# A change to a kernel

A Trainium2 kernel in Tile for eight cores. Each change is traced through the code before it is run; then its result is given, and at the end why.

## The inputs

From the reference program:

~~~python
kernel_name = 'mk_seq_preln_d1_jaxref_r8_e18716'
~~~

The reference program's inputs, by name, type and shape, before any split over the cores:

~~~text
L0_attn_x: bfloat16 [4, 512, 256]
L0_attn_Wqk: bfloat16 [256, 256]
L0_attn_bqk: bfloat16 [256]
L0_attn_Wv: bfloat16 [256, 256]
L0_attn_bv: bfloat16 [256]
L0_attn_Wu: bfloat16 [256, 256]
L0_attn_bu: bfloat16 [256]
L0_attn_Wo: bfloat16 [256, 256]
L0_attn_bo: bfloat16 [256]
L0_attn_ln_g: bfloat16 [256]
L0_attn_ln_b: bfloat16 [256]
L0_ffn_gate_kernel: bfloat16 [256, 8]
L0_ffn_w0_kernel: bfloat16 [8, 256, 512]
L0_ffn_w1_kernel: bfloat16 [8, 256, 512]
L0_ffn_wo_kernel: bfloat16 [8, 512, 256]
~~~

## The kernel

This version passes the check below. Lines that stand in the diff are not repeated here, as marked.

~~~python
# ... lines 1 to 4 stand in the diff
from concourse.libnrt import (
    PhysicalAddress,
    get_dma_mask_from_physical,
    logical_to_physical_core_id,
# ... lines 9 to 18 stand in the diff
def kernel(tc, ins, outs):
    nc = tc.nc
# ... lines 21 to 341 stand in the diff
~~~

## The check

Each version is built for the chip and then run in the instruction-level simulator with its race detector on. The run must end, and the outputs must be finite and agree with the reference within bounds. A version can fail by a data race, a semaphore race, a deadlock, NaN or inf, wrong values, a read of memory that it has not written, or a refusal by the build. The simulator fills memory that was never written with NaN and refuses most reads of bytes that still belong to an earlier tile. Tile gives a tile its slot at its first write; tiles of one tag take their slots in the order in which the code first writes them, while other ready work may be reordered; a deadlock over slots is found when the kernel is built.

## Change 1, to the kernel above

~~~diff
--- before.py
+++ after.py
@@ -1,4 +1,5 @@
 import numpy as np
+import ml_dtypes
 import concourse.bass as bass
 import concourse.tile as tile
 from concourse import mybir
@@ -9,10 +10,14 @@
 )
 F32 = mybir.dt.float32
 BF16 = mybir.dt.bfloat16
+I32 = mybir.dt.int32
 ALU = mybir.AluOpType
 ACT = mybir.ActivationFunctionType
-POOL = mybir.EngineType.Pool
+AX = mybir.AxisListType
+ENG = mybir.EngineType
+POOL = ENG.Pool
 NE = 8
+CAP = 96
 EPS = 1e-5
 def input_shard_spec():
     return {"L0_attn_x": (("core_a", "core_b"), "hbm", None)}
@@ -21,321 +26,568 @@
     out = outs[0]
     x_d = ins["L0_attn_x"][0]
     p = np.arange(128)
-    ident_np = np.eye(128, dtype=np.float32)
-    bd_np = 0.5 * (p[:, None] // 16 == p[None, :] // 16).astype(np.float32)
-    const_d = nc.inline_tensor(np.concatenate([ident_np, bd_np], axis=1), name="consts")
+    ident_np = np.eye(128)
+    bd_np = 0.5 * (p[:, None] // 16 == p[None, :] // 16)
+    rank_np = 2.0 * (p[:, None] < p[None, :]) + np.eye(128)
+    odd_np = np.broadcast_to(2.0 * np.arange(CAP) + 1.0, (128, CAP))
+    const_np = np.concatenate([ident_np, bd_np, rank_np, odd_np], axis=1).astype(ml_dtypes.bfloat16)
+    const_d = nc.inline_tensor(const_np, name="consts")
     from contextlib import ExitStack
     with ExitStack() as ctx:
         cp = ctx.enter_context(tc.sbuf_pool(name="const", bufs=1))
         wp = ctx.enter_context(tc.sbuf_pool(name="work", bufs=1))
-        hp = ctx.enter_context(tc.sbuf_pool(name="hbuf", bufs=3))
+        hp = ctx.enter_context(tc.sbuf_pool(name="hbuf", bufs=2))
         psA = ctx.enter_context(tc.psum_pool(name="psA", bufs=1))
+        def bank(i, name, dt=F32, cols=512):
+            return psA.tile([128, cols], dt, name=name, tag=f"b{i}")
+        recv = ctx.enter_context(tc.sbuf_pool(name="recv", bufs=1))
+        kv_mine = recv.tile([128, 2, 128], F32, name="kv_mine")
+        kv_other = recv.tile([128, 2, 128], F32, name="kv_other")
+        res = recv.tile([128, 2, 256], BF16, name="res")
+        gath = recv.tile([128, 7, 2, 256], BF16, name="gath")
+        ctx.enter_context(
+            tc.manual_schedule(engines={ENG.PE, ENG.Activation, ENG.DVE, ENG.Pool, ENG.SP})
+        )
+        cc = ctx.enter_context(
+            tc.collective(replica_groups=[list(range(8))], shared_outs=[kv_other[:], gath[:]], sems=8)
+        )
+        s_kv, s_out = cc.sems[0], cc.sems[1:]
         x_sb = wp.tile([128, 2, 256], BF16, name="x_sb")
         nc.sync.dma_start(out=x_sb[:], in_=x_d.rearrange("(t p) d -> p t d", p=128))
-        cst = cp.tile([128, 256], F32, name="cst")
+        cst = cp.tile([128, 384 + CAP], BF16, name="cst")
         nc.scalar.dma_start(out=cst[:], in_=const_d[:, :])
-        wkv = cp.tile([128, 2, 768], BF16, name="wkv")
-        for i, nm in enumerate(("Wqk", "Wv", "Wu")):
-            nc.sync.dma_start(
-                out=wkv[:, :, i * 256 : (i + 1) * 256],
-                in_=ins["L0_attn_" + nm][:].rearrange("(c p) m -> p c m", p=128),
-            )
-        brow = cp.tile([1, 1024], BF16, name="brow")
-        for i, nm in enumerate(("bqk", "bv", "bu", "bo")):
-            nc.scalar.dma_start(
-                out=brow[:, i * 256 : (i + 1) * 256], in_=ins["L0_attn_" + nm][:].unsqueeze(0)
-            )
-        gb = cp.tile([128, 2, 2], BF16, name="gb")
-        nc.scalar.dma_start(
-            out=gb[:, 0, :], in_=ins["L0_attn_ln_g"][:].rearrange("(c p) -> p c", p=128)
-        )
-        nc.scalar.dma_start(
-            out=gb[:, 1, :], in_=ins["L0_attn_ln_b"][:].rearrange("(c p) -> p c", p=128)
-        )
+        ident, mask, rnk, odd = cst[:, 0:128], cst[:, 128:256], cst[:, 256:384], cst[:, 384:]
+        brow = cp.tile([1, 6, 256], BF16, name="brow")
+        def load_row(i, nm):
+            nc.scalar.dma_start(out=brow[:, i, :], in_=ins["L0_attn_" + nm][:].unsqueeze(0))
+        wqv = cp.tile([128, 2, 512], BF16, name="wqv")
+        wu = cp.tile([128, 2, 256], BF16, name="wu")
         wo = cp.tile([128, 2, 256], BF16, name="wo")
+        gk = cp.tile([128, 2, 8], BF16, name="gk")
+        wr = lambda nm: ins["L0_attn_" + nm][:].rearrange("(c p) m -> p c m", p=128)
+        nc.sync.dma_start(out=wqv[:, :, 0:256], in_=wr("Wqk"))
+        nc.scalar.dma_start(out=wqv[:, :, 256:512], in_=wr("Wv"))
+        load_row(0, "bqk")
+        load_row(1, "bv")
+        nc.sync.dma_start(out=wo[:], in_=wr("Wo"))
+        nc.sync.dma_start(out=wu[:], in_=wr("Wu"))
         nc.sync.dma_start(
-            out=wo[:], in_=ins["L0_attn_Wo"][:].rearrange("(c p) m -> p c m", p=128)
-        )
-        gk = cp.tile([128, 2, 8], BF16, name="gk")
-        nc.scalar.dma_start(
             out=gk[:], in_=ins["L0_ffn_gate_kernel"][:].rearrange("(c p) e -> p c e", p=128)
         )
+        load_row(2, "bu")
+        load_row(3, "bo")
+        load_row(4, "ln_g")
+        load_row(5, "ln_b")
         w0 = [cp.tile([128, 2, 512], BF16, name=f"w0_{e}") for e in range(NE)]
         w1 = [cp.tile([128, 2, 512], BF16, name=f"w1_{e}") for e in range(NE)]
         w2 = [cp.tile([128, 4, 256], BF16, name=f"w2_{e}") for e in range(NE)]
-        for e in range(NE):
-            nc.sync.dma_start(
-                out=w0[e][:], in_=ins["L0_ffn_w0_kernel"][e].rearrange("(c p) m -> p c m", p=128)
-            )
-            nc.sync.dma_start(
-                out=w1[e][:], in_=ins["L0_ffn_w1_kernel"][e].rearrange("(c p) m -> p c m", p=128)
-            )
-            nc.sync.dma_start(
-                out=w2[e][:], in_=ins["L0_ffn_wo_kernel"][e].rearrange("(c p) m -> p c m", p=128)
-            )
-        ident = cp.tile([128, 128], BF16, name="ident")
-        nc.gpsimd.tensor_copy(ident[:], cst[:, 0:128])
-        mask = cst[:, 128:256]
+        def load_expert(e):
+            for w, nm in ((w0, "w0"), (w1, "w1"), (w2, "wo")):
+                nc.sync.dma_start(
+                    out=w[e][:],
+                    in_=ins[f"L0_ffn_{nm}_kernel"][e].rearrange("(c p) m -> p c m", p=128),
+                )
+        for e in range(3):
+            load_expert(e)
         ones = cp.tile([128, 256], BF16, name="ones")
         nc.vector.memset(ones[:], 1.0)
-        twos = cp.tile([1, 128], BF16, name="twos")
+        j256 = cp.tile([128, 128], BF16, name="j256")
+        nc.vector.memset(j256[:], 1.0 / 256.0)
+        twos = cp.tile([128, 128], BF16, name="twos")
         nc.vector.memset(twos[:], 2.0)
         mhalf = cp.tile([128, 2], F32, name="mhalf")
         nc.vector.memset(mhalf[:], -0.5)
-        kv_mine = wp.tile([128, 2, 128], BF16, name="kv_mine")
-        kv_other = wp.tile([128, 2, 128], BF16, name="kv_other")
-        res = wp.tile([128, 2, 256], BF16, name="res")
-        gath = wp.tile([128, 8, 2, 256], BF16, name="gath")
-        nc.gpsimd.memset(gath[:], 0.0)
-        def layernorm(src, dst, nm):
-            mv = wp.tile([128, 2, 2], F32, name=f"mv{nm}")
-            rs = wp.tile([128, 2], F32, name=f"rs{nm}")
-            for t in range(2):
-                st = wp.tile([128, 6], F32, name=f"st{nm}{t}")
-                nc.vector.bn_stats(out=st[:], in_=src[:, t, :])
-                nc.vector.bn_aggr(out=mv[:, t, :], in_=st[:])
+        warm = wp.tile([128, 1], F32, name="warm")
+        nc.scalar.activation(warm[:], ones[:, 0:1], ACT.Exp)
+        pw = bank(7, "pw")
+        for i in range(12):
+            nc.tensor.matmul(pw[:, 0:256], ones[:, 0:128], ones[:], start=True, stop=True)
+        def stats(src, mv, nm, t):
+            st = wp.tile([128, 6], F32, name=f"st{nm}{t}")
+            nc.vector.bn_stats(out=st[:], in_=src[:, t, :])
+            nc.vector.bn_aggr(out=mv[:, t, :], in_=st[:])
+        def rstd(mv, rs):
             nc.vector.tensor_scalar(out=rs[:], in0=mv[:, :, 1], scalar1=EPS, scalar2=None, op0=ALU.add)
             nc.gpsimd.tensor_tensor(out=rs[:], in0=rs[:], in1=mhalf[:], op=ALU.pow)
+        def normalise(src, dst, mv, rs):
             for t in range(2):
                 nc.vector.tensor_scalar(
                     out=dst[:, t, :], in0=src[:, t, :], scalar1=mv[:, t, 0:1], scalar2=rs[:, t : t + 1],
                     op0=ALU.subtract, op1=ALU.mult,
                 )
-        def transpose_to(src, dst, nm):
-            pt = psA.tile([128, 2, 256], BF16, name="pt" + nm, tag="pt")
+        xn = wp.tile([128, 2, 256], BF16, name="xn")
+        mv1 = wp.tile([128, 2, 2], F32, name="mv1")
+        rs1 = wp.tile([128, 2], F32, name="rs1")
+        for t in range(2):
+            stats(x_sb, mv1, "a", t)
+        rstd(mv1, rs1)
+        nc.gpsimd.memset(gath[:], 0.0)
+        normalise(x_sb, xn, mv1, rs1)
+        xT = wp.tile([128, 2, 256], BF16, name="xT")
+        pxr = bank(2, "pxr", BF16, 1024)
+        pxT = pxr[:, 0:512].rearrange("p (c n) -> p c n", c=2)
+        for c in range(2):
+            for t in range(2):
+                nc.tensor.transpose(
+                    pxT[:, c, t * 128 : (t + 1) * 128], x_sb[:, t, c * 128 : (c + 1) * 128], ident
+                )
+        nc.scalar.activation(xT[:], pxT, ACT.Copy)
+        xnT = wp.tile([128, 2, 256], BF16, name="xnT")
+        pnr = bank(3, "pnr", BF16, 1024)
+        pxn = pnr[:, 0:512].rearrange("p (c n) -> p c n", c=2)
+        for t in range(2):
+            for c in range(2):
+                nc.tensor.transpose(
+                    pxn[:, c, t * 128 : (t + 1) * 128], xn[:, t, c * 128 : (c + 1) * 128], ident
+                )
+        nc.vector.tensor_copy(xnT[:, 0, :], pxn[:, 0, :])
+        nc.scalar.activation(xnT[:, 1, :], pxn[:, 1, :], ACT.Copy)
+        k_sb = wp.tile([128, 2, 256], BF16, name="k_sb")
+        v_sb = wp.tile([128, 2, 256], BF16, name="v_sb")
+        pkv = [bank(4 + t, f"pkv{t}") for t in range(2)]
+        for t in range(2):
+            nc.tensor.matmul(
+                pkv[t][:], ones[0:1, 0:128], brow[0:1, 0:2, :].rearrange("o r d -> o (r d)"),
+                start=True, stop=False,
+            )
+            for c in range(2):
+                nc.tensor.matmul(
+                    pkv[t][:], xnT[:, c, t * 128 : (t + 1) * 128], wqv[:, c, :],
+                    start=False, stop=(c == 1),
+                )
+        for t in range(2):
+            ex = wp.tile([128, 256], F32, name=f"ex{t}")
+            th = wp.tile([128, 256], F32, name=f"th{t}")
+            nc.scalar.activation(ex[:], pkv[t][:, 0:256], ACT.Exp)
+            nc.scalar.activation(th[:], pkv[t][:, 256:512], ACT.Tanh, scale=0.5)
+            nc.vector.tensor_scalar(
+                out=ex[:], in0=ex[:], scalar1=1.0, scalar2=-1.0, op0=ALU.min, op1=ALU.add
+            )
+            nc.vector.tensor_tensor(out=k_sb[:, t, :], in0=pkv[t][:, 0:256], in1=ex[:], op=ALU.max)
+            nc.vector.scalar_tensor_tensor(
+                out=v_sb[:, t, :], in0=th[:], scalar=1.0, in1=pkv[t][:, 256:512],
+                op0=ALU.add, op1=ALU.mult,
+            )
+        pq = bank(7, "pq")
+        pu = bank(1, "pu")
+        def proj(ps, w, off, r):
+            for g in range(2):
+                cs = slice(g * 256, (g + 1) * 256)
+                nc.tensor.matmul(
+                    ps[:, cs], brow[0:1, r, g * 128 : (g + 1) * 128], ones[0:1, 0:256],
+                    start=True, stop=False,
+                )
+                for c in range(2):
+                    nc.tensor.matmul(
+                        ps[:, cs], w[:, c, off + g * 128 : off + (g + 1) * 128], xnT[:, c, :],
+                        start=False, stop=(c == 1),
+                    )
+        proj(pq, wqv, 0, 0)
+        pk2 = bank(6, "pk2")
+        for t in range(2):
+            for g in range(2):
+                nc.tensor.matmul(
+                    pk2[:, t * 256 + g * 128 : t * 256 + (g + 1) * 128],
+                    k_sb[:, t, g * 128 : (g + 1) * 128],
+                    v_sb[:, t, g * 128 : (g + 1) * 128], start=True, stop=True,
+                )
+        proj(pu, wu, 0, 2)
+        kv1 = wp.tile([128, 2, 128], F32, name="kv1")
+        nc.vector.tensor_tensor(
+            out=kv1[:], in0=pk2[:, 0:256].rearrange("p (g m) -> p g m", g=2),
+            in1=mask.unsqueeze(1).to_broadcast([128, 2, 128]), op=ALU.mult,
+        )
+        kv2 = wp.tile([128, 2, 128], F32, name="kv2")
+        nc.vector.tensor_tensor(
+            out=kv2[:], in0=pk2[:, 256:512].rearrange("p (g m) -> p g m", g=2),
+            in1=mask.unsqueeze(1).to_broadcast([128, 2, 128]), op=ALU.mult,
+        )
+        nc.vector.tensor_tensor(out=kv_mine[:], in0=kv1[:], in1=kv2[:], op=ALU.add)
+        for arm in tc.SwitchCoreId([POOL], n=128):
+            me = arm.pa.phys
+            pa = PhysicalAddress.from_phys(me ^ 1)
+            cc.remote_dma(
+                kv_other[:], kv_mine[:], remote_sem=s_kv, pid=pa.pnc, routing_id=pa.rid,
+                dma_engine_mask=get_dma_mask_from_physical(me, me ^ 1),
+            )
+        for e in range(3, NE):
+            for w in (w0, w1, w2):
+                nc.vector.memset(w[e][0:1, 0, 0:2], 0.0)
+        for e in range(3, NE):
+            load_expert(e)
+        cc.wait_inc(s_kv, 16, acquire=[kv_other[:]])
+        eq = wp.tile([128, 512], F32, name="eq")
+        nc.scalar.activation(eq[:], pq[:], ACT.Exp)
+        qT = wp.tile([128, 2, 256], BF16, name="qT")
+        fl = lambda a: a.rearrange("p a b -> p (a b)")
+        nc.vector.tensor_scalar(
+            out=eq[:], in0=eq[:], scalar1=1.0, scalar2=-1.0, op0=ALU.min, op1=ALU.add
+        )
+        nc.vector.tensor_tensor(out=fl(qT[:]), in0=pq[:], in1=eq[:], op=ALU.max)
+        tu = wp.tile([128, 512], F32, name="tu")
+        u2 = wp.tile([128, 2, 256], F32, name="u2")
+        nc.scalar.activation(tu[:], pu[:], ACT.Tanh, scale=0.5)
+        nc.vector.scalar_tensor_tensor(
+            out=fl(u2[:]), in0=tu[:], scalar=1.0, in1=pu[:], op0=ALU.add, op1=ALU.mult
+        )
+        nc.scalar.activation(warm[:], ones[:, 0:1], ACT.Silu)
+        pgc = bank(0, "pgc")
+        for i in range(3):
+            for c in range(2):
+                j = i * 2 + c
+                nc.tensor.matmul(
+                    pgc[:, j : j + 1], brow[0:1, 3 + i, c * 128 : (c + 1) * 128], ones[0:1, 0:1],
+                    start=True, stop=True,
+                )
+        for c in range(2):
+            nc.tensor.matmul(pgc[:, 8:16], j256[:], gk[:, c, :], start=(c == 0), stop=(c == 1))
+        cols = wp.tile([128, 16], F32, name="cols")
+        nc.scalar.activation(cols[:], pgc[:, 0:16], ACT.Copy)
+        bocol = wp.tile([128, 2], BF16, name="bocol")
+        nc.gpsimd.tensor_copy(bocol[:], cols[:, 0:2])
+        gkc = wp.tile([128, 2, 8], F32, name="gkc")
+        gkh = wp.tile([128, 2, 2, 8], BF16, name="gkh")
+        def split(src, dst):
+            nc.gpsimd.tensor_copy(dst[:, 0], src[:])
+            nc.gpsimd.tensor_tensor(out=dst[:, 1], in0=src[:], in1=dst[:, 0], op=ALU.subtract)
+        nc.gpsimd.tensor_tensor(
+            out=gkc[:], in0=gk[:], in1=cols[:, 8:16].unsqueeze(1).to_broadcast([128, 2, 8]), op=ALU.subtract
+        )
+        split(gkc, gkh)
+        woT = wp.tile([128, 2, 256], BF16, name="woT")
+        pwr = bank(2, "pwr", BF16, 1024)
+        pwT = pwr[:, 0:512].rearrange("p (c n) -> p c n", c=2)
+        for c in range(2):
+            for g in range(2):
+                nc.tensor.transpose(
+                    pwT[:, c, g * 128 : (g + 1) * 128], wo[:, g, c * 128 : (c + 1) * 128], ident
+                )
+        nc.scalar.activation(woT[:], pwT, ACT.Copy)
+        pG = bank(3, "pG")
+        for g in range(2):
+            n = 0
+            for c in range(2):
+                for hl in range(2):
+                    nc.tensor.matmul(
+                        pG[:, g * 8 : (g + 1) * 8], woT[:, c, g * 128 : (g + 1) * 128], gkh[:, hl, c, :],
+                        start=(n == 0), stop=(n == 3),
+                    )
+                    n += 1
+        Gf = wp.tile([128, 2, 8], F32, name="Gf")
+        nc.scalar.activation(fl(Gf[:]), pG[:, 0:16], ACT.Copy)
+        Gh = wp.tile([128, 2, 2, 8], BF16, name="Gh")
+        split(Gf, Gh)
+        ug = wp.tile([128, 2, 256], F32, name="ug")
+        ub = wp.tile([128, 2, 256], BF16, name="ub")
+        for g in range(2):
+            nc.vector.tensor_scalar(
+                out=ub[:, g, :], in0=u2[:, g, :], scalar1=cols[:, 4 + g : 5 + g], scalar2=0.5,
+                op0=ALU.mult, op1=ALU.mult,
+            )
+        for g in range(2):
+            nc.vector.tensor_scalar(
+                out=ug[:, g, :], in0=u2[:, g, :], scalar1=cols[:, 2 + g : 3 + g], scalar2=8.0,
+                op0=ALU.mult, op1=ALU.mult,
+            )
+        xb = wp.tile([128, 2, 256], F32, name="xb")
+        pb = bank(4, "pb")
+        plx = bank(3, "plx")
+        for t in range(2):
+            tk = slice(t * 128, (t + 1) * 128)
+            ps = pb[:, t * 256 : (t + 1) * 256]
+            nc.tensor.matmul(ps, ones[0:1, 0:128], brow[0:1, 3, :], start=True, stop=False)
+            for g in range(2):
+                nc.tensor.matmul(ps, ub[:, g, tk], wo[:, g, :], start=False, stop=(g == 1))
+        nc.vector.tensor_tensor(out=fl(xb[:]), in0=pb[:], in1=fl(x_sb[:]), op=ALU.add)
+        for t in range(2):
+            tk = slice(t * 128, (t + 1) * 128)
+            terms = []
+            for c in range(2):
+                for hl in range(2):
+                    terms.append((xT[:, c, tk], gkh[:, hl, c, :]))
+                    terms.append((bocol[:, c : c + 1].to_broadcast([128, 128]), gkh[:, hl, c, :]))
+                    terms.append((ub[:, c, tk], Gh[:, hl, c, :]))
+            for n, (a, b) in enumerate(terms):
+                nc.tensor.matmul(
+                    plx[:, t * 8 : (t + 1) * 8], a, b, start=(n == 0), stop=(n == len(terms) - 1)
+                )
+        lgx = wp.tile([128, 2, 8], F32, name="lgx")
+        nc.scalar.activation(fl(lgx[:]), plx[:, 0:16], ACT.Copy)
+        KVc = wp.tile([128, 2, 256], BF16, name="KVc")
+        kvs = wp.tile([128, 2, 128], F32, name="kvs")
+        ks = wp.tile([128, 2], F32, name="ks")
+        for g in range(2):
+            nc.vector.scalar_tensor_tensor(
+                out=kvs[:, g, :], in0=kv_other[:, g, :], scalar=1.0, in1=kv_mine[:, g, :],
+                op0=ALU.mult, op1=ALU.add, accum_out=ks[:, g : g + 1],
+            )
+        nc.vector.tensor_scalar(
+            out=ks[:], in0=ks[:], scalar1=-1.0 / 256.0, scalar2=None, op0=ALU.mult
+        )
+        for g in range(2):
+            own, oth = slice(g * 128, (g + 1) * 128), slice((1 - g) * 128, (2 - g) * 128)
+            nc.vector.tensor_scalar(
+                out=KVc[:, g, own], in0=kvs[:, g, :], scalar1=ks[:, g : g + 1], scalar2=None, op0=ALU.add
+            )
+            nc.vector.tensor_scalar(
+                out=KVc[:, g, oth], in0=ones[:, 0:128], scalar1=ks[:, g : g + 1], scalar2=None, op0=ALU.mult
+            )
+        po = bank(6, "po")
+        for g in range(2):
+            for h in range(2):
+                nc.tensor.matmul(
+                    po[:, g * 256 : (g + 1) * 256], KVc[:, h, g * 128 : (g + 1) * 128], qT[:, h, :],
+                    start=(h == 0), stop=(h == 1),
+                )
+        ssq = wp.tile([128, 2], F32, name="ssq")
+        rs16 = wp.tile([128, 2], F32, name="rs16")
+        pot = bank(5, "pot")
+        for t in range(2):
+            tk = slice(t * 128, (t + 1) * 128)
+            ps = pot[:, t * 256 : (t + 1) * 256]
+            for g in range(2):
+                nc.tensor.matmul(ps, qT[:, g, tk], KVc[:, g, :], start=(g == 0), stop=(g == 1))
+            junk = wp.tile([128, 256], F32, name=f"junk{t}")
+            nc.scalar.activation(junk[:], ps, ACT.Square, accum_out=ssq[:, t : t + 1])
+        w_ = wp.tile([128, 2, 256], BF16, name="w_")
+        for g in range(2):
+            nc.vector.tensor_tensor(
+                out=w_[:, g, :], in0=po[:, g * 256 : (g + 1) * 256], in1=ug[:, g, :], op=ALU.mult
+            )
+        nc.vector.tensor_scalar(
+            out=rs16[:], in0=ssq[:], scalar1=256.0 * EPS, scalar2=None, op0=ALU.add
+        )
+        nc.gpsimd.tensor_tensor(out=rs16[:], in0=rs16[:], in1=mhalf[:], op=ALU.pow)
+        plg = bank(0, "plg")
+        py1 = bank(7, "py1")
+        for t in range(2):
+            tk = slice(t * 128, (t + 1) * 128)
+            n = 0
+            for g in range(2):
+                for hl in range(2):
+                    nc.tensor.matmul(
+                        plg[:, t * 8 : (t + 1) * 8], w_[:, g, tk], Gh[:, hl, g, :],
+                        start=(n == 0), stop=(n == 3),
+                    )
+                    n += 1
+        for t in range(2):
+            tk = slice(t * 128, (t + 1) * 128)
+            for g in range(2):
+                nc.tensor.matmul(
+                    py1[:, t * 256 : (t + 1) * 256], w_[:, g, tk], wo[:, g, :], start=(g == 0), stop=(g == 1)
+                )
+        lg = wp.tile([128, 2, 8], F32, name="lg")
+        m8 = wp.tile([128, 2, 8], F32, name="m8")
+        sel = wp.tile([128, 2, 8], BF16, name="sel")
+        for t in range(2):
+            nc.vector.scalar_tensor_tensor(
+                out=lg[:, t, :], in0=plg[:, t * 8 : (t + 1) * 8], scalar=rs16[:, t : t + 1],
+                in1=lgx[:, t, :], op0=ALU.mult, op1=ALU.add,
+            )
+        for t in range(2):
+            nc.vector.max(out=m8[:, t, :], in_=lg[:, t, :])
+        for t in range(2):
+            nc.vector.tensor_scalar(
+                out=sel[:, t, :], in0=lg[:, t, :], scalar1=m8[:, t, 1:2], scalar2=None, op0=ALU.is_ge
+            )
+        x1 = wp.tile([128, 2, 256], F32, name="x1")
+        mv2 = wp.tile([128, 2, 2], F32, name="mv2")
+        rs2 = wp.tile([128, 2], F32, name="rs2")
+        for t in range(2):
+            nc.vector.scalar_tensor_tensor(
+                out=x1[:, t, :], in0=py1[:, t * 256 : (t + 1) * 256], scalar=rs16[:, t : t + 1],
+                in1=xb[:, t, :], op0=ALU.mult, op1=ALU.add,
+            )
+            stats(x1, mv2, "b", t)
+        rstd(mv2, rs2)
+        ppos = bank(3, "ppos")
+        nc.tensor.matmul(ppos[:, 0:8], rnk, sel[:, 0, :], start=True, stop=True)
+        nc.tensor.matmul(ppos[:, 8:16], twos[:], sel[:, 0, :], start=True, stop=False)
+        nc.tensor.matmul(ppos[:, 8:16], rnk, sel[:, 1, :], start=False, stop=True)
+        pcnt = bank(2, "pcnt")
+        for t in range(2):
+            nc.tensor.matmul(pcnt[0:1, 0:8], ones[:, 0:1], sel[:, t, :], start=(t == 0), stop=(t == 1))
+        pos = wp.tile([128, 2, 8], F32, name="pos")
+        nc.scalar.activation(fl(pos[:]), ppos[:, 0:16], ACT.Copy)
+        S = wp.tile([128, 2, 8, CAP], BF16, name="S")
+        def build(eng, es):
+            for e in es:
+                for t in range(2):
+                    eng.tensor_scalar(
+                        out=S[:, t, e, :], in0=odd, scalar1=pos[:, t, e : e + 1], scalar2=None,
+                        op0=ALU.is_equal,
+                    )
+        build(nc.vector, range(0, 4))
+        x2 = wp.tile([128, 2, 256], BF16, name="x2")
+        normalise(x1, x2, mv2, rs2)
+        build(nc.vector, range(4, 8))
+        z = wp.tile([128, 2, 8], F32, name="z")
+        rh = wp.tile([128, 2], F32, name="rh")
+        cmb2 = wp.tile([128, 2, 8], F32, name="cmb2")
+        nc.vector.tensor_scalar(out=rh[:], in0=rs2[:], scalar1=0.5, scalar2=None, op0=ALU.mult)
+        for t in range(2):
+            nc.vector.tensor_scalar(
+                out=z[:, t, :], in0=lg[:, t, :], scalar1=m8[:, t, 0:1], scalar2=None, op0=ALU.subtract
+            )
+            nc.vector.scalar_tensor_tensor(
+                out=z[:, t, :], in0=lg[:, t, :], scalar=m8[:, t, 1:2], in1=z[:, t, :],
+                op0=ALU.subtract, op1=ALU.add,
+            )
+            nc.scalar.activation(z[:, t, :], z[:, t, :], ACT.Tanh, scale=rh[:, t : t + 1])
+        nc.vector.scalar_tensor_tensor(
+            out=cmb2[:], in0=z[:], scalar=1.0, in1=sel[:], op0=ALU.add, op1=ALU.mult
+        )
+        cmbb = wp.tile([128, 2, 8], BF16, name="cmbb")
+        nc.vector.tensor_copy(cmbb[:], cmb2[:])
+        cnt = wp.tile([1, 9], I32, name="cnt")
+        cntf = wp.tile([1, 9], F32, name="cntf")
+        nc.vector.tensor_copy(cntf[0:1, 0:8], pcnt[0:1, 0:8])
+        nc.vector.tensor_reduce(out=cntf[0:1, 8:9], in_=cntf[0:1, 0:8], axis=AX.X, op=ALU.max)
+        nc.vector.tensor_copy(cnt[:], cntf[:])
+        cov = wp.tile([128, 2, 8], F32, name="cov")
+        nc.vector.tensor_scalar(
+            out=cov[:], in0=pos[:], scalar1=2.0 * CAP, scalar2=0.5, op0=ALU.is_gt, op1=ALU.mult
+        )
+        nc.vector.tensor_tensor(out=cov[:], in0=cov[:], in1=cmb2[:], op=ALU.mult)
+        xg = wp.tile([128, 2, 8, CAP], BF16, name="xg")
+        HC = 4 * CAP
+        for half in range(2):
+            for c in range(2):
+                pg = bank(4 + half * 2 + c, f"pg{half}{c}")
+                for t in range(2):
+                    nc.tensor.matmul(
+                        pg[:, 0:HC], x2[:, t, c * 128 : (c + 1) * 128],
+                        S[:, t, half * 4 : half * 4 + 4, :].rearrange("p e s -> p (e s)"),
+                        start=(t == 0), stop=(t == 1),
+                    )
+                dst = xg[:, c, half * 4 : half * 4 + 4, :].rearrange("p e s -> p (e s)")
+                if c == 0:
+                    nc.scalar.activation(dst, pg[:, 0:HC], ACT.Copy)
+                else:
+                    nc.vector.tensor_copy(dst, pg[:, 0:HC])
+        ST = wp.tile([CAP, 8, 256], BF16, name="ST")
+        pws = bank(0, "pws")
+        wsl = wp.tile([CAP, 8], F32, name="wsl")
+        def scatter_prep():
+            for half in range(2):
+                pst = bank(2 + half, f"pst{half}", BF16, 1024)
+                for i in range(4):
+                    e = half * 4 + i
+                    for t in range(2):
+                        nc.tensor.transpose(
+                            pst[0:CAP, i * 256 + t * 128 : i * 256 + (t + 1) * 128], S[:, t, e, :], ident
+                        )
+                nc.scalar.activation(
+                    ST[:, half * 4 : half * 4 + 4, :].rearrange("p e n -> p (e n)"), pst[0:CAP, :], ACT.Copy
+                )
+            for e in range(NE):
+                for t in range(2):
+                    nc.tensor.matmul(
+                        pws[0:CAP, e : e + 1], S[:, t, e, :], cmbb[:, t, e : e + 1],
+                        start=(t == 0), stop=(t == 1),
+                    )
+            nc.vector.tensor_scalar(
+                out=wsl[:], in0=pws[0:CAP, 0:8], scalar1=0.5, scalar2=None, op0=ALU.mult
+            )
+        hT = {}
+        def up(e):
+            p0, p1 = bank(4 + 2 * (e % 2), f"p0_{e}"), bank(5 + 2 * (e % 2), f"p1_{e}")
+            for ps, w in ((p0, w0[e]), (p1, w1[e])):
+                for m in range(4):
+                    for c in range(2):
+                        nc.tensor.matmul(
+                            ps[:, m * CAP : (m + 1) * CAP], w[:, c, m * 128 : (m + 1) * 128], xg[:, c, e, :],
+                            start=(c == 0), stop=(c == 1),
+                        )
+            sl = hp.tile([128, HC], BF16, name="sl")
+            nc.scalar.activation(sl[:], p0[:, 0:HC], ACT.Silu)
+            hT[e] = hp.tile([128, 4, CAP], BF16, name="hT")
+            nc.vector.tensor_tensor(out=fl(hT[e][:]), in0=p1[:, 0:HC], in1=sl[:], op=ALU.mult)
+        pout = []
+        def down(e):
+            py = bank(0 if e % 2 else 2, f"py_{e}")
+            for m in range(4):
+                nc.tensor.matmul(
+                    py[0:CAP, 0:256], hT[e][:, m, :], w2[e][:, m, :], start=(m == 0), stop=(m == 3)
+                )
+            y = hp.tile([CAP, 256], BF16, name="y")
+            nc.scalar.activation(y[:], py[0:CAP, 0:256], ACT.Copy, scale=wsl[:, e : e + 1])
+            return y
+        def scatter(e, y):
+            for t in range(2):
+                nc.tensor.matmul(
+                    pout[t][:, 0:256], ST[:, e, t * 128 : (t + 1) * 128], y[:], start=(e == 0), stop=(e == 7)
+                )
+        up(0)
+        scatter_prep()
+        up(1)
+        ys = {}
+        pout += [bank(1, "pout0"), bank(3, "pout1")]
+        for e in range(NE):
+            ys[e] = down(e)
+            if e + 2 < NE:
+                up(e + 2)
+            if e >= 1:
+                scatter(e - 1, ys[e - 1])
+        scatter(NE - 1, ys[NE - 1])
+        over = nc.values_load(cnt[0:1, 8:9], min_val=0, max_val=256)
+        with tc.If(over > CAP):
+            x2T = wp.tile([128, 2, 256], BF16, name="x2T")
+            ptr = bank(2, "ptr", BF16, 1024)
+            pt = ptr[:, 0:512].rearrange("p (c n) -> p c n", c=2)
             for c in range(2):
                 for t in range(2):
                     nc.tensor.transpose(
-                        pt[:, c, t * 128 : (t + 1) * 128],
-                        src[:, t, c * 128 : (c + 1) * 128],
-                        ident[:],
-                    )
-            nc.vector.tensor_copy(dst[:], pt[:])
-        with tc.collective(
-            replica_groups=[list(range(8))], shared_outs=[kv_other[:], gath[:]], sems=2
-        ) as cc:
-            s_kv, s_out = cc.sems
-            xn = wp.tile([128, 2, 256], BF16, name="xn")
-            layernorm(x_sb, xn, "a")
-            xnT = wp.tile([128, 2, 256], BF16, name="xnT")
-            transpose_to(xn, xnT, "a")
-            k_sb = wp.tile([128, 2, 256], BF16, name="k_sb")
-            v_sb = wp.tile([128, 2, 256], BF16, name="v_sb")
-            for t in range(2):
-                pkv = psA.tile([128, 512], F32, name=f"pkv{t}", tag=f"mm{t}")
-                nc.tensor.matmul(pkv[:], ones[0:1, 0:128], brow[0:1, 0:512], start=True, stop=False)
-                for c in range(2):
-                    nc.tensor.matmul(
-                        pkv[:], xnT[:, c, t * 128 : (t + 1) * 128], wkv[:, c, 0:512],
-                        start=False, stop=(c == 1),
-                    )
-                ex = wp.tile([128, 256], F32, name=f"ex{t}")
-                th = wp.tile([128, 256], F32, name=f"th{t}")
-                nc.scalar.activation(ex[:], pkv[:, 0:256], ACT.Exp)
-                nc.scalar.activation(th[:], pkv[:, 256:512], ACT.Tanh, scale=0.5)
-                nc.vector.tensor_scalar(
-                    out=ex[:], in0=ex[:], scalar1=1.0, scalar2=-1.0, op0=ALU.min, op1=ALU.add
-                )
-                nc.vector.tensor_tensor(out=k_sb[:, t, :], in0=pkv[:, 0:256], in1=ex[:], op=ALU.max)
-                nc.vector.scalar_tensor_tensor(
-                    out=v_sb[:, t, :], in0=th[:], scalar=1.0, in1=pkv[:, 256:512],
-                    op0=ALU.add, op1=ALU.mult,
-                )
-            pk2 = psA.tile([128, 2, 128], F32, name="pk2", tag="kv")
-            for g in range(2):
-                for t in range(2):
-                    nc.tensor.matmul(
-                        pk2[:, g, :], k_sb[:, t, g * 128 : (g + 1) * 128],
-                        v_sb[:, t, g * 128 : (g + 1) * 128], start=(t == 0), stop=(t == 1),
-                    )
-            for g in range(2):
-                nc.vector.tensor_tensor(out=kv_mine[:, g, :], in0=pk2[:, g, :], in1=mask, op=ALU.mult)
-            for arm in tc.SwitchCoreId([POOL], n=128):
-                me = arm.pa.phys
-                pa = PhysicalAddress.from_phys(me ^ 1)
-                cc.remote_dma(
-                    kv_other[:], kv_mine[:], remote_sem=s_kv, pid=pa.pnc, routing_id=pa.rid,
-                    dma_engine_mask=get_dma_mask_from_physical(me, me ^ 1),
-                )
-            cc.wait_inc(s_kv, 16, acquire=[kv_other[:]])
-            qT = wp.tile([128, 2, 256], BF16, name="qT")
-            pq = psA.tile([128, 2, 256], F32, name="pq", tag="q")
-            pu = psA.tile([128, 2, 256], F32, name="pu", tag="u")
-            for ps, off, bo_ in ((pq, 0, 0), (pu, 512, 512)):
-                for g in range(2):
-                    nc.tensor.matmul(
-                        ps[:, g, :], brow[0:1, bo_ + g * 128 : bo_ + (g + 1) * 128], ones[0:1, 0:256],
-                        start=True, stop=False,
-                    )
-                    for c in range(2):
-                        nc.tensor.matmul(
-                            ps[:, g, :], wkv[:, c, off + g * 128 : off + (g + 1) * 128], xnT[:, c, :],
-                            start=False, stop=(c == 1),
-                        )
-            eq = wp.tile([128, 2, 256], F32, name="eq")
-            nc.scalar.activation(eq[:], pq[:], ACT.Exp)
-            nc.vector.tensor_scalar(
-                out=eq[:], in0=eq[:], scalar1=1.0, scalar2=-1.0, op0=ALU.min, op1=ALU.add
-            )
-            nc.vector.tensor_tensor(out=qT[:], in0=pq[:], in1=eq[:], op=ALU.max)
-            tu = wp.tile([128, 2, 256], F32, name="tu")
-            u2 = wp.tile([128, 2, 256], BF16, name="u2")
-            nc.scalar.activation(tu[:], pu[:], ACT.Tanh, scale=0.5)
-            nc.vector.scalar_tensor_tensor(
-                out=u2[:], in0=tu[:], scalar=1.0, in1=pu[:], op0=ALU.add, op1=ALU.mult
-            )
-            gbf = wp.tile([128, 2, 2], F32, name="gbf")
-            nc.vector.tensor_copy(gbf[:], gb[:])
-            ug = wp.tile([128, 2, 256], BF16, name="ug")
-            ub = wp.tile([128, 2, 256], BF16, name="ub")
-            for g in range(2):
-                nc.vector.tensor_scalar(
-                    out=ug[:, g, :], in0=u2[:, g, :], scalar1=gbf[:, 0, g : g + 1], scalar2=8.0,
-                    op0=ALU.mult, op1=ALU.mult,
-                )
-                nc.vector.tensor_scalar(
-                    out=ub[:, g, :], in0=u2[:, g, :], scalar1=gbf[:, 1, g : g + 1], scalar2=0.5,
-                    op0=ALU.mult, op1=ALU.mult,
-                )
-            xb = wp.tile([128, 2, 256], F32, name="xb")
-            for t in range(2):
-                tk = slice(t * 128, (t + 1) * 128)
-                pb = psA.tile([128, 256], F32, name=f"pb{t}", tag=f"mm{t}")
-                nc.tensor.matmul(pb[:], ones[0:1, 0:128], brow[0:1, 768:1024], start=True, stop=False)
-                for g in range(2):
-                    nc.tensor.matmul(pb[:], ub[:, g, tk], wo[:, g, :], start=False, stop=(g == 1))
-                nc.vector.tensor_tensor(out=xb[:, t, :], in0=pb[:], in1=x_sb[:, t, :], op=ALU.add)
-            KVc = wp.tile([128, 2, 256], BF16, name="KVc")
-            kvs = wp.tile([128, 2, 128], F32, name="kvs")
-            ks = wp.tile([128, 2], F32, name="ks")
-            for g in range(2):
-                nc.vector.scalar_tensor_tensor(
-                    out=kvs[:, g, :], in0=kv_other[:, g, :], scalar=1.0, in1=kv_mine[:, g, :],
-                    op0=ALU.mult, op1=ALU.add, accum_out=ks[:, g : g + 1],
-                )
-            nc.vector.tensor_scalar(
-                out=ks[:], in0=ks[:], scalar1=-1.0 / 256.0, scalar2=None, op0=ALU.mult
-            )
-            for g in range(2):
-                own, oth = slice(g * 128, (g + 1) * 128), slice((1 - g) * 128, (2 - g) * 128)
-                nc.vector.tensor_scalar(
-                    out=KVc[:, g, own], in0=kvs[:, g, :], scalar1=ks[:, g : g + 1], scalar2=None, op0=ALU.add
-                )
-                nc.vector.tensor_scalar(
-                    out=KVc[:, g, oth], in0=ones[:, 0:128], scalar1=ks[:, g : g + 1], scalar2=None, op0=ALU.mult
-                )
-            ssq = wp.tile([128, 2], F32, name="ssq")
-            rs16 = wp.tile([128, 2], F32, name="rs16")
-            for t in range(2):
-                tk = slice(t * 128, (t + 1) * 128)
-                pot = psA.tile([128, 256], F32, name=f"pot{t}", tag=f"mm{t}")
-                for g in range(2):
-                    nc.tensor.matmul(pot[:], qT[:, g, tk], KVc[:, g, :], start=(g == 0), stop=(g == 1))
-                junk = wp.tile([128, 256], F32, name=f"junk{t}")
-                nc.scalar.activation(junk[:], pot[:], ACT.Square, accum_out=ssq[:, t : t + 1])
-            nc.vector.tensor_scalar(
-                out=rs16[:], in0=ssq[:], scalar1=256.0 * EPS, scalar2=None, op0=ALU.add
-            )
-            nc.gpsimd.tensor_tensor(out=rs16[:], in0=rs16[:], in1=mhalf[:], op=ALU.pow)
-            po = psA.tile([128, 2, 256], F32, name="po", tag="o")
-            for g in range(2):
-                for h in range(2):
-                    nc.tensor.matmul(
-                        po[:, g, :], KVc[:, h, g * 128 : (g + 1) * 128], qT[:, h, :],
-                        start=(h == 0), stop=(h == 1),
-                    )
-            w_ = wp.tile([128, 2, 256], BF16, name="w_")
-            nc.vector.tensor_tensor(out=w_[:], in0=po[:], in1=ug[:], op=ALU.mult)
-            x1 = wp.tile([128, 2, 256], F32, name="x1")
-            for t in range(2):
-                tk = slice(t * 128, (t + 1) * 128)
-                py = psA.tile([128, 256], F32, name=f"py{t}", tag=f"mm{t}")
-                for g in range(2):
-                    nc.tensor.matmul(py[:], w_[:, g, tk], wo[:, g, :], start=(g == 0), stop=(g == 1))
-                nc.vector.scalar_tensor_tensor(
-                    out=x1[:, t, :], in0=py[:], scalar=rs16[:, t : t + 1], in1=xb[:, t, :],
-                    op0=ALU.mult, op1=ALU.add,
-                )
-            x2 = wp.tile([128, 2, 256], BF16, name="x2")
-            layernorm(x1, x2, "b")
-            x2T = wp.tile([128, 2, 256], BF16, name="x2T")
-            transpose_to(x2, x2T, "b")
-            comb = wp.tile([128, 2, 8], F32, name="comb")
-            for t in range(2):
-                pg = psA.tile([128, 8], F32, name=f"pg{t}", tag="kv")
-                for c in range(2):
-                    nc.tensor.matmul(
-                        pg[:], x2T[:, c, t * 128 : (t + 1) * 128], gk[:, c, :], start=(c == 0), stop=(c == 1)
-                    )
-                lg = wp.tile([128, 8], F32, name=f"lg{t}")
-                nc.vector.tensor_copy(lg[:], pg[:])
-                m8 = wp.tile([128, 8], F32, name=f"m8{t}")
-                nc.vector.max(out=m8[:], in_=lg[:])
-                nm = wp.tile([128, 1], F32, name=f"nm{t}")
-                nc.vector.tensor_scalar(out=nm[:], in0=m8[:, 0:1], scalar1=-1.0, scalar2=None, op0=ALU.mult)
-                ee = wp.tile([128, 8], F32, name=f"ee{t}")
-                nc.scalar.activation(ee[:], lg[:], ACT.Exp, bias=nm[:])
-                den = wp.tile([128, 1], F32, name=f"den{t}")
-                nc.vector.scalar_tensor_tensor(
-                    out=comb[:, t, :], in0=lg[:], scalar=m8[:, 1:2], in1=ee[:], op0=ALU.is_ge, op1=ALU.mult,
-                    accum_out=den[:],
-                )
-                nc.vector.reciprocal(den[:], den[:])
-                nc.vector.tensor_scalar(
-                    out=comb[:, t, :], in0=comb[:, t, :], scalar1=den[:], scalar2=None, op0=ALU.mult
-                )
+                        pt[:, c, t * 128 : (t + 1) * 128], x2[:, t, c * 128 : (c + 1) * 128], ident
+                    )
+            nc.vector.tensor_copy(x2T[:], pt)
             for e in range(NE):
-                hT = hp.tile([128, 4, 256], BF16, name="hT")
+                hD = hp.tile([128, 4, 256], BF16, name="hD")
                 for half in range(2):
-                    p0 = psA.tile([128, 2, 256], F32, name="p0", tag="q")
-                    p1 = psA.tile([128, 2, 256], F32, name="p1", tag="u")
+                    p0, p1 = bank(4 + 2 * half, "q0"), bank(5 + 2 * half, "q1")
                     for ps, w in ((p0, w0[e]), (p1, w1[e])):
                         for i in range(2):
                             m = half * 2 + i
                             for c in range(2):
                                 nc.tensor.matmul(
-                                    ps[:, i, :], w[:, c, m * 128 : (m + 1) * 128], x2T[:, c, :],
-                                    start=(c == 0), stop=(c == 1),
+                                    ps[:, i * 256 : (i + 1) * 256], w[:, c, m * 128 : (m + 1) * 128],
+                                    x2T[:, c, :], start=(c == 0), stop=(c == 1),
                                 )
-                    sl = hp.tile([128, 2, 256], BF16, name="sl")
-                    nc.scalar.activation(sl[:], p0[:], ACT.Silu)
+                    sD = hp.tile([128, 512], BF16, name="sD")
+                    nc.scalar.activation(sD[:], p0[:], ACT.Silu)
                     nc.vector.tensor_tensor(
-                        out=hT[:, half * 2 : half * 2 + 2, :], in0=p1[:], in1=sl[:], op=ALU.mult
+                        out=fl(hD[:, half * 2 : half * 2 + 2, :]), in0=p1[:], in1=sD[:], op=ALU.mult
                     )
                 for t in range(2):
-                    py = psA.tile([128, 256], F32, name="pye", tag=f"mm{t}")
+                    py = bank(0 if t else 2, "pyd")
                     for m in range(4):
                         nc.tensor.matmul(
-                            py[:], hT[:, m, t * 128 : (t + 1) * 128], w2[e][:, m, :],
+                            py[:, 0:256], hD[:, m, t * 128 : (t + 1) * 128], w2[e][:, m, :],
                             start=(m == 0), stop=(m == 3),
                         )
-                    dst = res if e == NE - 1 else x1
                     nc.vector.scalar_tensor_tensor(
-                        out=dst[:, t, :], in0=py[:], scalar=comb[:, t, e : e + 1], in1=x1[:, t, :],
+                        out=x1[:, t, :], in0=py[:, 0:256], scalar=cov[:, t, e : e + 1], in1=x1[:, t, :],
                         op0=ALU.mult, op1=ALU.add,
                     )
-            total = 0
-            for arm in tc.SwitchCoreId([POOL], n=512):
-                me = arm.pa.phys
-                lg_ = arm.logical
-                rank = lg_ % 8
-                base = lg_ - rank
-                tgt = logical_to_physical_core_id(base, arm.node_id_4, trn_type="TRN2")
-                mask_ = get_dma_mask_from_physical(me, tgt)
-                pa = PhysicalAddress.from_phys(tgt)
+        for t in range(2):
+            nc.vector.tensor_tensor(out=res[:, t, :], in0=pout[t][:, 0:256], in1=x1[:, t, :], op=ALU.add)
+        for arm in tc.SwitchCoreId([POOL], n=512):
+            me = arm.pa.phys
+            rank = arm.logical % 8
+            base = arm.logical - rank
+            phys = [logical_to_physical_core_id(base + r, arm.node_id_4, trn_type="TRN2") for r in range(8)]
+            if rank == 0:
+                for r in range(1, 8):
+                    n = bin(get_dma_mask_from_physical(phys[r], me)).count("1")
+                    cc.wait_inc(s_out[r - 1], n, acquire=[gath[:, r - 1]])
+            else:
+                pa = PhysicalAddress.from_phys(phys[0])
                 cc.remote_dma(
-                    gath[:, rank], res[:], remote_sem=s_out, pid=pa.pnc, routing_id=pa.rid,
-                    dma_engine_mask=mask_,
-                )
-                if rank == 0:
-                    tot = sum(
-                        bin(get_dma_mask_from_physical(
-                            logical_to_physical_core_id(base + r, arm.node_id_4, trn_type="TRN2"), me
-                        )).count("1")
-                        for r in range(8)
-                    )
-                    cc.wait_inc(s_out, tot, acquire=[gath[:]])
+                    gath[:, rank - 1], res[:], remote_sem=s_out[rank - 1], pid=pa.pnc, routing_id=pa.rid,
+                    dma_engine_mask=get_dma_mask_from_physical(me, phys[0]),
+                )
         ov = out[:].rearrange("b n d -> (b n) d").rearrange("(r t p) d -> p r t d", r=8, t=2)
-        for r in range(8):
+        nc.sync.dma_start(out=ov[:, 0], in_=res[:])
+        for r in range(1, 8):
             eng = nc.sync if r % 2 == 0 else nc.scalar
-            eng.dma_start(out=ov[:, r], in_=gath[:, r])
+            eng.dma_start(out=ov[:, r], in_=gath[:, r - 1])
~~~

### Trace

1. Hunks in order.
   - Imports: `ml_dtypes` is added.
   - Names: `I32`, `AX`, `ENG` and `CAP = 96` are added.
   - Constants: `const_np` becomes bf16, 128+128+128+96 = 480 columns.
   - Pools: `hp` goes from 3 to 2 bufs. PSUM moves to tags `b0`..`b7`, one bank each. A `recv` pool holds `kv_mine`, `kv_other`, `res` and `gath` (now 7 slots).
   - Scheduling: `manual_schedule` covers five engines. The collective opens early with 8 semaphores.
   - Loads: split per weight. Experts 3..7 load after a small memset.
   - Attention: banks renamed, gate logits formed early through `pgc`, `pG`, `plx` and `plg`.
   - MoE: tokens gathered through `S`, run through `up`/`down`/`scatter`, with an `If` fallback for more than 96 tokens.
   - Output: one semaphore per sender, `res` stored directly as rank 0.

2. Constants. Is bf16 exact? `odd` reaches 2·95+1 = 191, below 256, so it is exact, as are 0, 0.5, 1 and 2. `rnk` gives a selected token 2·(earlier selected)+1 and an unselected one an even number, so `is_equal` against odd values picks only selected tokens. Tile t=1 adds `twos` times `sel[:, 0]`. The counts stay in fp32 PSUM.

3. Bank sizes. `bank(...)` is 512 fp32 or 1024 bf16, 2048 bytes, one bank. `pst` uses 4·256 = 1024 bf16 columns. `up` uses 4·96 = 384 columns. Eight tags fill eight banks exactly.

4. Accumulation groups. Does a `start=True` clear another open group? In `proj`, `pb`, `plx`, `plg`, `ppos`, `pws` and `up`, each group in a bank closes before the next opens. `pout[0]` and `pout[1]` stay open from e=0 to e=7, but in separate tags `b1` and `b3`, and `down` uses `b0` and `b2`, `up` `b4`..`b7`. Nothing clears them.

5. Slots of the expert loop. First trip: `down(0)` reads `hT[0]`, then `up(2)` reuses that slot after `hT[1]` took the other. Trip e=1: `down(1)`, `up(3)`, `scatter(0)`. Trip e=2: `down(2)` needs the slot of `ys[0]`, already released by `scatter(0)`. Last: `down(7)`, `scatter(6)`, `scatter(7)`. With 2 bufs no tile waits on later work, and program order on PE forms no cycle.

6. Bank handover. `pout1` takes `b3` after `pst1`; its first write is `scatter(0, ...)`, after `scatter_prep()` has copied `pst1`. `py_1` takes `b0` after `pws`, read by `wsl`. In the fallback, `ptr` takes `b2` after `py_6`. The order of writes agrees with the code.

7. Operands. Vector operations with PSUM each have one PSUM tensor: `in0=po[...]`, `in1=ug`; `in0=p1`, `in1=sl`; `pout[t]` with `x1`. Pool touches only SBUF: `bocol` comes from `cols`, not from `pgc`. `bocol[...].to_broadcast([128, 128])` as stationary operand has column step 0, inside the range the Trainium skill gives for fast weight load.

8. Are all PSUM reads written? Taking several of the new evacuations in turn:
   - `pxT`, `pxn`, `pwT`: four 128-column transposes each cover 512 columns.
   - `pG[:, 0:16]`: g = 0, 1 writes 0:8 and 8:16.
   - `plx[:, 0:16]` and `ppos[:, 0:16]`: both halves written.
   - `pcnt[0:1, 0:8]` and `pws[0:CAP, 0:8]`: covered.
   - `pgc[:, 0:16]`: `for i in range(3)`, `for c in range(2)`, `j = i * 2 + c`. First trip j=0, a middle trip i=1, c=0 gives j=2, last j=5. The gate mean writes `pgc[:, 8:16]`. Columns 6 and 7 are written by nobody.

9. Does an earlier write cover columns 6 and 7? `pgc = bank(0, "pgc")` is the first tile of tag `b0`; the warm-up uses `b7`, the transposes `b2` and `b3`, `pkv` `b4` and `b5`, `pk2` `b6`, `pu` `b1`. No memset names `pgc`. A `start=True` matmul clears bits over the bank, not data, as the Trainium skill's PSUM page states. So `nc.scalar.activation(cols[:], pgc[:, 0:16], ACT.Copy)` reads two fp32 columns in all 128 partitions that were never written, on every core.

10. Do those values reach an output? `cols` is used as 0:2 (`bocol`), 2:4 (`ug`), 4:6 (`ub`) and 8:16 (`gkc`). Columns 6 and 7 are dead, so the outputs stay finite from this source. The check, however, names the read itself as a failure.

11. The logits. With `gkc` centred over rows, the layer-norm mean drops out; `lg` is unscaled but the positive rstd keeps the order. `z` sums `lg - m8[0]` and `lg - m8[1]`, so `1 + tanh` gives twice the two-way softmax weight, halved by `wsl`. `cov` takes rank 96 and above through `pos > 192`. The algebra holds; bf16 hi/lo splits keep the routing close to fp32.

12. Collective order. `nc.gpsimd.memset(gath[:], 0.0)` now sits after the collective opens. Could a peer's write meet it? Pool's memset is traced before rank 0's `remote_dma` of `kv_mine`, which goes to core 1 alone. For cores 1..7 the closing line would be the collective's ready signal, whose placement is not printed. This stays open. Each sender has its own semaphore `s_out[rank - 1]` and each wait one sender, so no wait can be met by another sender's increments.

13. Expert loads. The memsets on `w[e][0:1, 0, 0:2]` precede DMAs over the same tiles; Tile tracks that write-after-write. Space is small: eight experts take 49,152 bytes per partition.

14. Weighing. The read of `pgc` columns 6 and 7 is certain on every schedule and comes early, before any gather. The `gath` memset against remote writes is only possible and much later. Expected first failure: the ScalarE copy of `pgc[:, 0:16]` reading unwritten PSUM. The doubt is whether the simulator objects when the values are dead.

Verdict before the run: it reads memory that it has not written, or goes out of bounds (chance of passing: 33 in 100).

### Result

The version read memory that it had not written, or went out of bounds.

~~~text
concourse.bass_interp.WorkerFailure: Worker process crashed during simulation: 1 (exit code 1), 2 (exit code 1), 3 (exit code 1), 4 (exit code 1), 5 (exit code 1), 6 (exit code 1), 7 (exit code 1), 8 (exit code 1)
Worker 1 raised RuntimeError: Attempt to read data for psum tensor pgc_441 (id: 9) accessed memory that's partially uninitialized
(The other workers' errors are in this exception's `raised`, and on stderr.)
~~~

## Trying a fix

Steps 8 and 9 found this fault. The message's psum tensor `pgc_441` is the tile `pgc`, and "partially uninitialized" fits its unwritten columns 6 and 7. The repair must copy only written columns; step 10 shows that no reader of `cols` needs the other two.

~~~diff
--- before.py
+++ after.py
@@ -243,5 +243,6 @@
             nc.tensor.matmul(pgc[:, 8:16], j256[:], gk[:, c, :], start=(c == 0), stop=(c == 1))
         cols = wp.tile([128, 16], F32, name="cols")
-        nc.scalar.activation(cols[:], pgc[:, 0:16], ACT.Copy)
+        nc.scalar.activation(cols[:, 0:6], pgc[:, 0:6], ACT.Copy)
+        nc.scalar.activation(cols[:, 8:16], pgc[:, 8:16], ACT.Copy)
         bocol = wp.tile([128, 2], BF16, name="bocol")
         nc.gpsimd.tensor_copy(bocol[:], cols[:, 0:2])
~~~

The two copies read `pgc` columns 0 to 5 and 8 to 15, all written by the matmuls above them, and they fill every column of `cols` that is read later. No tile, bank or semaphore is added. The run stopped early, so later faults may be hidden: the `gath` memset beside remote writes, the placement of the ready signals, or the routing numerics. These leave a real but smaller chance of failure. Chance of passing: 72 in 100.

The patched version failed with a data race.

~~~text
concourse.bass_interp.WorkerRaceCondition: Worker process crashed during simulation: 1 (exit code 1)
Worker 1 raised bass_rust.RaceCondition: Multi-core race on gath_112: prior op issued by core 0, current op issued by core 5 (detected on core 0)
WRITE(gath_112) without proper synchronization with prior op WRITE(gath_112) which is core 0 Pool instruction #7, but this WRITE is only synchronized with core 0 Pool instructions through #4.
Prior Instruction I-205 :  PL Memset wait:S[DMAHOSTGEN0_88]>=16 out=[dt.bfloat16@gath_112_set:[[3584, 128], [1, 3584]]] mode=Const constant=0  update:S[Pool_88]++1 layer=timed_kernel
[cut]
~~~

### A second try, on top of the first

The `pgc` fault is gone; the first patch held, and another fault that it hid now shows. On `gath_112`, core 5's write meets core 0's earlier write, the Pool Memset I-205, which is Pool instruction #7. Core 5 is ordered only behind core 0's Pool instructions through #4. The rest of the message is cut. Change 1 moved `nc.gpsimd.memset(gath[:], 0.0)` from before `tc.collective` to behind `rstd(mv1, rs1)`, inside it, so the ready signal likely leaves before the memset. The exchange through `s_kv` ties core 0 only to core 1; core 5 sends straight to `gath[:, rank - 1]`. Step 12 left this open. The memset must precede the opening that names `gath[:]` in `shared_outs`. It must also stay, because the other ranks receive nothing but store `gath`. `kv_other` has no local write to move.

~~~diff
--- before.py
+++ after.py
@@ -49,4 +49,5 @@
             tc.manual_schedule(engines={ENG.PE, ENG.Activation, ENG.DVE, ENG.Pool, ENG.SP})
         )
+        nc.gpsimd.memset(gath[:], 0.0)
         cc = ctx.enter_context(
             tc.collective(replica_groups=[list(range(8))], shared_outs=[kv_other[:], gath[:]], sems=8)
@@ -122,5 +123,4 @@
             stats(x_sb, mv1, "a", t)
         rstd(mv1, rs1)
-        nc.gpsimd.memset(gath[:], 0.0)
         normalise(x_sb, xn, mv1, rs1)
         xT = wp.tile([128, 2, 256], BF16, name="xT")
~~~

The memset now precedes the opening of the collective, as in the version that passed, so a peer's permission to write `gath` should cover it. Its place inside `manual_schedule` keeps it first in Pool order, and it adds no tile or semaphore. The doubt is whether the ready signal waits for that write under a manual schedule, and whether a later race or the routing values still fail. Chance of passing: 80 in 100.

The patched version passed the check.

The pass confirms both repairs together; the `gath` move alone was not tested with the `pgc` fault present, and the patched version was not run on a chip. The move cures the race on `gath`; the split copy of `pgc` removes a read whose values nothing used. The patch gives up only the place of the memset behind `rstd(mv1, rs1)`. "the other ranks receive nothing" holds for `gath` only: each core receives into `kv_other`. The time of the ready signal was a guess at unprinted code.

## Why change 1 failed

The check's rule decides the first fault: a read may cover only written PSUM, dead columns included. The Trainium skill's PSUM page adds that `first_mm` clears bits, not data, so a `start=True` matmul fills no gap. Before the change no evacuation was wider than its matmuls: the gate tile `pg` had eight columns, all written.

The second rule is that a remote write needs an order behind the receiver's own earlier writes to the same bytes. A wait on `s_out` orders only later uses of `gath`, so it cannot order the memset before a sender. Before the change `nc.gpsimd.memset(gath[:], 0.0)` stood ahead of `tc.collective`, and that place protected it.

On a chip, as far as `pgc` goes, only the checker's objection remains: the stale words would land in `cols` 6 and 7, which the failing version never uses, and ScalarE works element by element along each partition (not run).

The trace in hindsight. Steps 8 and 9 decided the first fault, and both hold. The result settles step 14's doubt: the simulator objects even when the values are dead.

Step 12's doubt about `nc.gpsimd.memset(gath[:], 0.0)` was a second, real fault. The first try's run reported it as a race once the read of `pgc` was mended. Step 14 called it only possible, and it had to be: the ready signal's placement is not printed. The patched version zeroes `gath` before the collective opens, and it passed. Step 12 was right that separate semaphores keep one sender's increments from meeting another's wait, but they do not order a local write made before any wait.

To carry over. When several small matmul results are packed into one PSUM bank and evacuated by a single copy, list the columns each matmul writes and check that their union covers the copied range, including columns nobody uses later. When a collective is opened earlier, check that the local writes that prepare its shared buffers still come before the opening, or are ordered in another way before every peer's write to those bytes.
